# A change to a kernel

A Trainium2 kernel in Tile. Each change is traced through the code before it is run; then its result is given, and at the end why.

## The kernel

This version passes the check below.

~~~python
from contextlib import ExitStack
import concourse.bass as bass
import concourse.tile as tile
from concourse import mybir
from concourse._compat import with_exitstack
from concourse.bass import ds, ts
from concourse.masks import make_identity
F32 = mybir.dt.float32
I32 = mybir.dt.int32
AF = mybir.ActivationFunctionType
ALU = mybir.AluOpType
AX = mybir.AxisListType
SCALING = 32.0 / 16.0
@with_exitstack
def kernel_body(
    ctx: ExitStack,
    tc: tile.TileContext,
    xq: bass.AP,
    xr: bass.AP,
    ids: bass.AP,
    wq: bass.AP,
    bq: bass.AP,
    base_b: bass.AP,
    ar: bass.AP,
    router_b: bass.AP,
    bT: bass.AP,
    emap: bass.AP,
    outq: bass.AP,
):
    nc = tc.nc
    P = 128
    B = ids.shape[1]
    S = 256
    KC = 8
    KH = 4
    OH = 512
    NA = wq.shape[0]
    N = emap.shape[1]
    ER = bT.shape[0]
    E = (N + 1) // 2
    R = ER // E
    GB = 4
    NTT = S // P
    assert ER == P and E == 8 and B % GB == 0
    const = ctx.enter_context(tc.tile_pool(name="const", bufs=1))
    ypool = ctx.enter_context(tc.tile_pool(name="y", bufs=1))
    wpool = ctx.enter_context(tc.tile_pool(name="w", bufs=8))
    dram = ctx.enter_context(
        tc.tile_pool(name="scratch", bufs=1, space=bass.MemoryType.DRAM)
    )
    NS = 4
    left_raw = dram.tile([7, P, NS, 4 * P], F32, name="left_raw")
    left_sum = dram.tile([7, P, NS, 3 * P], F32, name="left_sum")
    ids_sb = const.tile([1, B], I32, name="ids_sb")
    nc.sync.dma_start(ids_sb, ids)
    rb = const.tile([P, N], F32, name="rb")
    nc.scalar.dma_start(rb, router_b.to_broadcast([P, N]))
    em_i = const.tile([P, N], I32, name="em_i")
    nc.scalar.dma_start(em_i, emap.to_broadcast([P, N]))
    bb = const.tile([P, KC], F32, name="bb")
    nc.scalar.dma_start(bb, base_b)
    ys = [
        ypool.tile([P, 2, 2, 2, 2, 2, S], F32, name=f"y{g}") for g in range(B // GB)
    ]
    hwTs = [const.tile([P, 2, 2, S], F32, name=f"hwT{g}") for g in range(B // GB)]
    up = const.tile([P, 3, 2, S], F32, name="up")
    upd = const.tile([P, 3, S], F32, name="upd")
    def weigh(b, route, ident, ar_sb, rpool, ps_h, ps_t):
        y = ys[b // GB]
        th, bi = b % GB // 2, b % 2
        h = rpool.tile([P, NTT, ER], F32, name="h")
        lg = rpool.tile([P, NTT, N], F32, name="lg")
        for j in range(NTT):
            ph = ps_h.tile([P, ER + N], F32, name="ph")
            for k in range(KC):
                nc.tensor.matmul(
                    ph,
                    lhsT=y[:, k // KH, th, k % KH // 2, bi, k % 2, ts(j, P)],
                    rhs=ar_sb[:, k, :],
                    start=(k == 0),
                    stop=(k == KC - 1),
                )
            nc.scalar.copy(h[:, j, :], ph[:, :ER])
            nc.vector.tensor_add(lg[:, j, :], ph[:, ER:], rb)
        mx = rpool.tile([P, NTT], F32, name="mx")
        nc.vector.tensor_reduce(mx, lg, AX.X, ALU.max)
        nc.vector.tensor_sub(lg, lg, mx.unsqueeze(2).to_broadcast([P, NTT, N]))
        ex = rpool.tile([P, NTT, N], F32, name="ex")
        nc.scalar.activation(ex, lg, AF.Exp)
        den = rpool.tile([P, NTT], F32, name="den")
        nc.vector.tensor_reduce(den, ex, AX.X, ALU.add)
        rden = rpool.tile([P, NTT], F32, name="rden")
        nc.vector.reciprocal(rden, den)
        pr = rpool.tile([P, NTT, N], F32, name="pr")
        nc.vector.tensor_mul(pr, ex, rden.unsqueeze(2).to_broadcast([P, NTT, N]))
        top = rpool.tile([P, NTT, 8], F32, name="top")
        rest = rpool.tile([P, NTT, N], F32, name="rest")
        for j in range(NTT):
            nc.vector.max(out=top[:, j, :], in_=pr[:, j, :])
            nc.vector.match_replace(
                out=rest[:, j, :],
                in_to_replace=top[:, j, :],
                in_values=pr[:, j, :],
                imm_value=0.0,
            )
        kept = rpool.tile([P, NTT, N], F32, name="kept")
        nc.vector.tensor_sub(kept, pr, rest)
        w = rpool.tile([P, NTT, E], F32, name="w")
        for j in range(NTT):
            kr = rpool.tile([P, E, N], F32, name="kr")
            nc.vector.tensor_mul(
                kr, route, kept[:, j, :].unsqueeze(1).to_broadcast([P, E, N])
            )
            nc.vector.tensor_reduce(w[:, j, :], kr, AX.X, ALU.add)
        hw = rpool.tile([P, NTT, ER], F32, name="hw")
        nc.vector.tensor_mul(
            hw.rearrange("p j (e r) -> p (j e) r", r=R),
            h.rearrange("p j (e r) -> p (j e) r", r=R),
            w.rearrange("p j e -> p (j e)").unsqueeze(2).to_broadcast([P, NTT * E, R]),
        )
        pt = ps_t.tile([P, S], F32, name="pt")
        for j in range(NTT):
            nc.tensor.transpose(pt[:, ts(j, P)], hw[:, j, :], ident)
        nc.vector.tensor_copy(hwTs[b // GB][:, th, bi, :], pt)
    with ExitStack() as phase:
        cpool = phase.enter_context(tc.tile_pool(name="c1", bufs=1))
        xpool = phase.enter_context(tc.tile_pool(name="x", bufs=2))
        tpool = phase.enter_context(tc.tile_pool(name="t", bufs=2))
        rpool = phase.enter_context(tc.tile_pool(name="route", bufs=2))
        mpool = phase.enter_context(tc.tile_pool(name="m", bufs=1))
        ps = phase.enter_context(
            tc.tile_pool(name="ps", bufs=2, space=bass.MemoryType.PSUM)
        )
        ps_h = phase.enter_context(
            tc.tile_pool(name="ps_h", bufs=1, space=bass.MemoryType.PSUM)
        )
        ps_t = phase.enter_context(
            tc.tile_pool(name="ps_t", bufs=1, space=bass.MemoryType.PSUM)
        )
        ident = cpool.tile([P, P], F32, name="ident")
        make_identity(nc, ident)
        em_f = cpool.tile([P, N], F32, name="em_f")
        nc.vector.tensor_copy(em_f, em_i)
        route = cpool.tile([P, E, N], F32, name="route")
        for e in range(E):
            nc.vector.tensor_scalar(
                route[:, e, :], em_f, float(e), SCALING, ALU.is_equal, ALU.mult
            )
        ar_sb = cpool.tile([P, KC, ER + N], F32, name="ar_sb")
        def block(acc, left, right, first, k_outer=False):
            order = [(m, k) for m in range(KH) for k in range(KH)]
            if k_outer:
                order.sort(key=lambda mk: mk[1])
            for n, (m, k) in enumerate(order):
                nc.tensor.matmul(
                    acc[:, m // 2, m % 2, :],
                    lhsT=left[:, k, ts(m, P)],
                    rhs=right[:, k, :],
                    start=(first and n == 0),
                    stop=(k == KH - 1),
                    skip_group_check=True,
                )
        spare = ys[-1].rearrange("p a b c d e t -> p (a b c d e t)")
        raw = spare[:, : 28 * P].rearrange("p (l q o) -> p l q o", l=7, q=4)
        summed = spare[:, 28 * P : 49 * P].rearrange("p (l q o) -> p l q o", l=7, q=3)
        def prepare(n):
            nc.sync.dma_start(spare[:, : 16 * P], bq[n])
            add, sub = nc.vector.tensor_add, nc.vector.tensor_sub
            add(raw[:, 4], raw[:, 3], raw[:, 2])
            sub(raw[:, 5], raw[:, 4], raw[:, 0])
            sub(raw[:, 3], raw[:, 0], raw[:, 3])
            sub(raw[:, 6], raw[:, 1], raw[:, 5])
            add(summed[:, :, 0], raw[:, :, 2], raw[:, :, 3])
            sub(summed[:, :, 1], summed[:, :, 0], raw[:, :, 0])
            sub(raw[:, :, 2], raw[:, :, 0], raw[:, :, 2])
            sub(summed[:, :, 2], raw[:, :, 1], summed[:, :, 1])
            for t, u in ((left_raw, raw), (left_sum, summed)):
                nc.sync.dma_start(
                    t[:, :, n].rearrange("l p f -> p l f"),
                    u.rearrange("p l q o -> p l (q o)"),
                )
        for b in range(B):
            x = xpool.tile([P, 2, 2, KH, P], F32, name="x")
            q = {n: wpool.tile([P, KH, OH], F32, name="wt") for n in ("a11", "a12", "a22", "a21")}
            def load_x(i, j):
                nc.sync.dma_start(
                    x[:, i, j].rearrange("p k t -> p (k t)"),
                    xq[b, :, ts(2 * i + j, KH * P)],
                )
            def load_w(name, i, parts=1):
                t, w = q[name].rearrange("p k o -> p (k o)"), KH * OH // parts
                for n in range(parts):
                    nc.sync.dma_start(
                        t[:, ts(n, w)],
                        wq[ds(adapter, 1), i, :, ts(n, w)].rearrange("e p f -> p (e f)"),
                    )
            if b == 0:
                load_x(0, 0)
            else:
                nc.sync.dma_start(x.rearrange("p i j k t -> p (i j k t)"), xq[b])
            adapter = nc.sync.value_load(ids_sb[0:1, b : b + 1], min_val=0, max_val=NA - 1)
            if b == 0:
                load_w("a11", 0, 4)
                load_x(1, 0)
                load_w("a12", 1, 4)
                load_x(0, 1)
                load_x(1, 1)
                load_w("a22", 3)
                load_w("a21", 2)
            else:
                load_w("a11", 0)
                load_w("a12", 1)
                load_w("a22", 3)
                load_w("a21", 2)
            if b == 0:
                nc.sync.dma_start(ar_sb.rearrange("p k n -> p (k n)"), ar)
                nc.sync.dma_start(up[:, :2].rearrange("p h q o -> p (h q o)"), bT)
                nc.vector.tensor_sub(up[:, 2], up[:, 0], up[:, 1])
                nc.vector.tensor_sub(upd, up[:, :, 0], up[:, :, 1])
            b11, b12, b21, b22 = x[:, 0, 0], x[:, 0, 1], x[:, 1, 0], x[:, 1, 1]
            t1 = tpool.tile([P, KH, P], F32, name="t1")
            nc.vector.tensor_sub(t1, b12, b11)
            t2 = tpool.tile([P, KH, P], F32, name="t2")
            nc.vector.tensor_sub(t2, b22, t1)
            t4 = tpool.tile([P, KH, P], F32, name="t4")
            nc.vector.tensor_sub(t4, b21, t2)
            nc.vector.tensor_sub(b12, b22, b12)
            a11, a12, a21, a22 = q["a11"], q["a12"], q["a21"], q["a22"]
            s1 = wpool.tile([P, KH, OH], F32, name="wt")
            nc.vector.tensor_add(s1, a21, a22)
            s2 = wpool.tile([P, KH, OH], F32, name="wt")
            nc.vector.tensor_sub(s2, s1, a11)
            nc.vector.tensor_sub(a21, a11, a21)
            s4 = wpool.tile([P, KH, OH], F32, name="wt")
            nc.vector.tensor_sub(s4, a12, s2)
            def out(oh, th):
                return ys[b // GB][:, oh, b % GB // 2, :, b % 2, :, ts(th, P)]
            pa = ps.tile([P, 2, 2, P], F32, name="pa")
            pb = ps.tile([P, 2, 2, P], F32, name="pb")
            pc = ps.tile([P, 2, 2, P], F32, name="pc")
            m1 = mpool.tile([P, 2, 2, P], F32, name="m1")
            u2 = mpool.tile([P, 2, 2, P], F32, name="u2")
            m5 = mpool.tile([P, 2, 2, P], F32, name="m5")
            block(pa, a11, b11, True, b == 0)
            nc.scalar.copy(m1, pa)
            block(pb, a12, b21, True, b == 0)
            nc.vector.tensor_add(out(0, 0), pb, m1)
            if b == 0:
                pd = ps.tile([P, 2, 2, P], F32, name="pb")
                block(pd, a22, t4, True)
                nc.scalar.copy(out(1, 0), pd)
            block(pc, s1, t1, True)
            nc.scalar.copy(m5, pc)
            block(pa, s2, t2, False)
            nc.scalar.copy(u2, pa)
            block(pc, s4, b22, False)
            nc.vector.tensor_add(out(0, 1), pc, u2)
            block(pa, a21, b12, False)
            nc.vector.tensor_add(out(1, 1), pa, m5)
            if b > 0:
                weigh(b - 1, route, ident, ar_sb, rpool, ps_h, ps_t)
            if b == 0:
                nc.vector.tensor_add(out(1, 0), pa, out(1, 0))
            else:
                block(pa, a22, t4, False)
                nc.scalar.copy(out(1, 0), pa)
            if b < NS:
                prepare(b)
        weigh(B - 1, route, ident, ar_sb, rpool, ps_h, ps_t)
    with ExitStack() as phase:
        tpool = phase.enter_context(tc.tile_pool(name="t2", bufs=1))
        lpool = phase.enter_context(tc.tile_pool(name="l2", bufs=8))
        mpool = phase.enter_context(tc.tile_pool(name="m2", bufs=1))
        qpool = phase.enter_context(tc.tile_pool(name="q2", bufs=6))
        xpool = phase.enter_context(tc.tile_pool(name="x2", bufs=3))
        ps = phase.enter_context(
            tc.tile_pool(name="ps", bufs=2, space=bass.MemoryType.PSUM)
        )
        def block(acc, left, right, first, up=None, hw=None):
            for mi in range(2):
                for k in range(2):
                    nc.tensor.matmul(
                        acc[:, mi, :],
                        lhsT=left[:, 2 * k + mi, :],
                        rhs=right[:, k, :],
                        start=(first and mi == 0 and k == 0),
                        stop=(up is None and k == 1),
                        skip_group_check=True,
                    )
                if up is not None:
                    nc.tensor.matmul(
                        acc[:, mi, :],
                        lhsT=up[:, ts(mi, P)],
                        rhs=hw,
                        start=False,
                        stop=True,
                        skip_group_check=True,
                    )
        def product(left, right, base, into, u=None, hw=None):
            ra = wpool.tile([P, NS, 4 * P], F32, name="wt")
            nc.sync.dma_start(
                ra.rearrange("p s f -> p (s f)"), left_raw[left].rearrange("p s f -> p (s f)")
            )
            su = wpool.tile([P, NS, 3 * P], F32, name="wt")
            nc.sync.dma_start(
                su.rearrange("p s f -> p (s f)"), left_sum[left].rearrange("p s f -> p (s f)")
            )
            a11, a12, s3, a22 = (ra[:, :, ts(n, P)] for n in range(4))
            s1, s2, s4 = (su[:, :, ts(n, P)] for n in range(3))
            b11, b12, b21, b22 = right[:, 0, 0], right[:, 0, 1], right[:, 1, 0], right[:, 1, 1]
            def minus(x, y):
                t = lpool.tile([P, 2, S], F32, name="lt")
                nc.vector.tensor_sub(t, x, y)
                return t
            t1 = minus(b12, b11)
            t2 = minus(b22, t1)
            t3 = minus(b22, b12)
            t4 = minus(b21, t2)
            def take(dst, acc, i, j):
                if base is None:
                    nc.scalar.copy(dst, acc)
                else:
                    nc.vector.tensor_add(dst, acc, base(i, j))
            def term(i, j):
                if u is None:
                    return ()
                if (i, j) == (0, 1):
                    return upd[:, u, :], hw[:, 1, :]
                return up[:, u, i, :], hw[:, j, :]
            pa = ps.tile([P, 2, S], F32, name="pa")
            pb = ps.tile([P, 2, S], F32, name="pb")
            pc = ps.tile([P, 2, S], F32, name="pc")
            c11, c12, c21, c22 = into(0, 0), into(0, 1), into(1, 0), into(1, 1)
            block(pa, a11, b11, True)
            take(c11, pa, 0, 0)
            block(pc, s1, t1, True, *term(1, 1))
            take(c22, pc, 1, 1)
            block(pa, s2, t2, False)
            take(c12, pa, 0, 1)
            block(pb, a12, b21, True, *term(0, 0))
            nc.vector.tensor_add(c11, pb, c11)
            yield 0, 0, c11
            block(pa, s3, t3, False)
            nc.vector.tensor_add(c22, pa, c22)
            yield 1, 1, c22
            block(pc, s4, b22, False, *term(0, 1))
            nc.vector.tensor_add(c12, pc, c12)
            yield 0, 1, c12
            block(pa, a22, t4, False, *term(1, 0))
            take(c21, pa, 1, 0)
            yield 1, 0, c21
        def fresh(i, j):
            return qpool.tile([P, 2, S], F32, name="q")
        for g in range(B // GB):
            y, hw = ys[g], hwTs[g]
            def finish(oh, th, i, j, q):
                n = ((g * 2 + oh) * 2 + th) * 4 + 2 * i + j
                xt = xpool.tile([P, 2, S], F32, name="xt")
                nc.sync.dma_start(xt.rearrange("p m t -> p (m t)"), xr[n])
                for mi in range(2):
                    c = oh * KH + 2 * i + mi
                    nc.vector.scalar_tensor_tensor(
                        q[:, mi], xt[:, mi], bb[:, c : c + 1], q[:, mi], ALU.add, ALU.add
                    )
                nc.sync.dma_start(outq[n], q.rearrange("p m t -> p (m t)"))
            def flat(t):
                return t.rearrange("p i j k o -> p (i j k o)")
            b11, b12, b21, b22 = y[:, 0, 0], y[:, 0, 1], y[:, 1, 0], y[:, 1, 1]
            u = mpool.tile([P, 2, 2, 2, S], F32, name="u")
            v = mpool.tile([P, 2, 2, 2, S], F32, name="v")
            def at(t):
                return lambda i, j: t[:, i, j]
            for _ in product(0, b11, None, at(u)):
                pass
            for r in product(1, b21, at(u), fresh, 0, hw[:, 0]):
                finish(0, 0, *r)
            nc.vector.tensor_sub(flat(b11), flat(b12), flat(b11))
            t2 = tpool.tile([P, 2, 2, 2, S], F32, name="t2")
            nc.vector.tensor_sub(flat(t2), flat(b22), flat(b11))
            for _ in product(5, t2, at(u), at(u)):
                pass
            for _ in product(4, b11, at(u), at(v), 1, hw[:, 1]):
                pass
            for r in product(6, b22, at(v), fresh, 2, hw[:, 1]):
                finish(0, 1, *r)
            nc.vector.tensor_sub(flat(b12), flat(b22), flat(b12))
            for i, j, q in product(3, b12, None, fresh):
                nc.vector.tensor_add(u[:, i, j], u[:, i, j], q)
                nc.vector.tensor_add(q, v[:, i, j], q)
                finish(1, 1, i, j, q)
            nc.vector.tensor_sub(flat(b21), flat(b21), flat(t2))
            for r in product(2, b21, at(u), fresh, 1, hw[:, 0]):
                finish(1, 0, *r)
def kernel(**inputs):
    import numpy as _np
    import concourse.bacc as _bacc
    import concourse.tile as _tile
    from concourse import mybir as _mybir
    from concourse.bass_utils import run_bass_kernel_spmd as _run
    a = {name: _np.asarray(v) for name, v in inputs.items()}
    x = a["x"]
    nb, ns, d = x.shape
    down = a["L0_ffn_A"].reshape(-1, d)
    up = a["L0_ffn_B"].transpose(0, 2, 1).reshape(-1, d)
    both = _np.concatenate([down, a["L0_ffn_router_W"]], axis=0).T
    def quarters(w):
        w = w.reshape(-1, 2, d // 2, 2, d // 256, 128).transpose(0, 1, 3, 5, 4, 2)
        return w.reshape(-1, 4, 128, d // 256 * (d // 2))
    base = a["L0_ffn_base_W"].reshape(2, 2, 2, 128, 2, 2, 2, 128)
    base = base.transpose(6, 2, 7, 0, 4, 1, 5, 3).reshape(4, 128, 4, -1)
    base = base[:, :, [0, 1, 3, 2]]
    laid = {
        "xq": x.reshape(nb, 2, 128, 2, d // 256, 128)
        .transpose(0, 5, 3, 1, 4, 2)
        .reshape(nb, 128, -1),
        "xr": x.reshape(nb // 4, 2, 2, ns, 2, 2, 2, 128)
        .transpose(0, 4, 1, 5, 2, 7, 6, 3)
        .reshape(nb // 4 * 16, 128, -1),
        "ids": a["itok_B_3_7"].reshape(1, nb),
        "wq": quarters(a["L0_cond_weight"]),
        "bq": base.reshape(4, 128, -1),
        "base_b": a["L0_ffn_base_b"].reshape(d // 128, 128).T,
        "ar": both.reshape(d // 128, 128, -1).transpose(1, 0, 2).reshape(128, -1),
        "router_b": a["L0_ffn_router_b"].reshape(1, -1),
        "bT": up,
        "emap": a["L0_ffn_expert_map"].reshape(1, -1),
    }
    nc = _bacc.Bacc("TRN2", target_bir_lowering=False, num_devices=1)
    arrays, args = {}, []
    for name, v in laid.items():
        v = _np.ascontiguousarray(v)
        arrays[f"in_{name}_dram"] = v
        args.append(
            nc.dram_tensor(
                f"in_{name}_dram", v.shape, _mybir.dt.from_np(v.dtype), kind="ExternalInput"
            ).ap()
        )
    shape = laid["xr"].shape
    args.append(nc.dram_tensor("out_0_dram", shape, F32, kind="ExternalOutput").ap())
    with _tile.TileContext(nc) as tc:
        kernel_body(tc, *args)
    r = _run(nc, [arrays], core_ids=[0])
    got = r.results[0]["out_0_dram"]
    got = got.reshape(nb // 4, 2, 2, 2, 2, 128, 2, ns).transpose(0, 2, 4, 7, 1, 3, 6, 5)
    return _np.ascontiguousarray(got).reshape(nb, ns, d)
~~~

## The check

Each version is built for the chip and then run in the instruction-level simulator with its race detector on. The run must end, and the outputs must be finite and agree with the reference within bounds. A version can fail by a data race, a semaphore race, a deadlock, NaN or inf, wrong values, a read of memory that it has not written, or a refusal by the build. The simulator fills memory that was never written with NaN and refuses most reads of bytes that still belong to an earlier tile. Tile gives a tile its slot at its first write; tiles of one tag take their slots in the order in which the code first writes them, while other ready work may be reordered; a deadlock over slots is found when the kernel is built. The race detector takes semaphore waits and drains, with what follows from them, as order. Queue order serves between TensorE's matmuls and transposes, except in the row-tile case below; on another engine it does not order a compute instruction's write after an earlier compute instruction's read, whatever the distance. It also counts as data races, when nothing orders them, two engines on one PSUM bank and 32-partition quadrant, reads included; two matmuls from different row tiles of one tiling mode into one bank and quadrant; and two Pool instructions in which different Q7 cores both read or both write the same 16 partitions, the cores being counted from each operand's start partition. A wait on an engine's compute instruction covers its earlier compute instructions. Most reads of SBUF or PSUM bytes last written under another tensor's name are refused, padding included.

## Change 1, to the kernel above

~~~diff
--- before.py
+++ after.py
@@ -65,7 +65,7 @@
     hwTs = [const.tile([P, 2, 2, S], F32, name=f"hwT{g}") for g in range(B // GB)]
     up = const.tile([P, 3, 2, S], F32, name="up")
     upd = const.tile([P, 3, S], F32, name="upd")
-    def weigh(b, route, ident, ar_sb, rpool, ps_h, ps_t):
+    def project(b, ar_sb, rpool, ps_h):
         y = ys[b // GB]
         th, bi = b % GB // 2, b % 2
         h = rpool.tile([P, NTT, ER], F32, name="h")
@@ -87,6 +87,8 @@
         nc.vector.tensor_sub(lg, lg, mx.unsqueeze(2).to_broadcast([P, NTT, N]))
         ex = rpool.tile([P, NTT, N], F32, name="ex")
         nc.scalar.activation(ex, lg, AF.Exp)
+        return h, ex
+    def weigh(h, ex, route, rpool):
         den = rpool.tile([P, NTT], F32, name="den")
         nc.vector.tensor_reduce(den, ex, AX.X, ALU.add)
         rden = rpool.tile([P, NTT], F32, name="rden")
@@ -97,6 +99,7 @@
         rest = rpool.tile([P, NTT, N], F32, name="rest")
         for j in range(NTT):
             nc.vector.max(out=top[:, j, :], in_=pr[:, j, :])
+        for j in range(NTT):
             nc.vector.match_replace(
                 out=rest[:, j, :],
                 in_to_replace=top[:, j, :],
@@ -118,16 +121,19 @@
             h.rearrange("p j (e r) -> p (j e) r", r=R),
             w.rearrange("p j e -> p (j e)").unsqueeze(2).to_broadcast([P, NTT * E, R]),
         )
+        return hw
+    def turn(b, hw, ident, ps_t):
         pt = ps_t.tile([P, S], F32, name="pt")
         for j in range(NTT):
             nc.tensor.transpose(pt[:, ts(j, P)], hw[:, j, :], ident)
-        nc.vector.tensor_copy(hwTs[b // GB][:, th, bi, :], pt)
+        nc.scalar.copy(hwTs[b // GB][:, b % GB // 2, b % 2, :], pt)
     with ExitStack() as phase:
         cpool = phase.enter_context(tc.tile_pool(name="c1", bufs=1))
         xpool = phase.enter_context(tc.tile_pool(name="x", bufs=2))
         tpool = phase.enter_context(tc.tile_pool(name="t", bufs=2))
         rpool = phase.enter_context(tc.tile_pool(name="route", bufs=2))
         mpool = phase.enter_context(tc.tile_pool(name="m", bufs=1))
+        prep = phase.enter_context(tc.tile_pool(name="prep", bufs=1))
         ps = phase.enter_context(
             tc.tile_pool(name="ps", bufs=2, space=bass.MemoryType.PSUM)
         )
@@ -160,34 +166,43 @@
                     stop=(k == KH - 1),
                     skip_group_check=True,
                 )
-        spare = ys[-1].rearrange("p a b c d e t -> p (a b c d e t)")
-        raw = spare[:, : 28 * P].rearrange("p (l q o) -> p l q o", l=7, q=4)
-        summed = spare[:, 28 * P : 49 * P].rearrange("p (l q o) -> p l q o", l=7, q=3)
+        spare = prep.tile([P, 28, P], F32, name="spare")
+        def prepare_load(n):
+            blocks = 12 if n < NS else 16
+            nc.sync.dma_start(
+                spare[:, :blocks].rearrange("p q o -> p (q o)"),
+                bq[n % NS, :, : blocks * P],
+            )
         def prepare(n):
-            nc.sync.dma_start(spare[:, : 16 * P], bq[n])
             add, sub = nc.vector.tensor_add, nc.vector.tensor_sub
-            add(raw[:, 4], raw[:, 3], raw[:, 2])
-            sub(raw[:, 5], raw[:, 4], raw[:, 0])
-            sub(raw[:, 3], raw[:, 0], raw[:, 3])
-            sub(raw[:, 6], raw[:, 1], raw[:, 5])
+            ls = 3 if n < NS else 4
+            raw = spare[:, : 4 * ls].rearrange("p (l q) o -> p l q o", l=ls)
+            summed = spare[:, 4 * ls : 7 * ls].rearrange("p (l q) o -> p l q o", l=ls)
+            if ls == 4:
+                add(raw[:, 2], raw[:, 3], raw[:, 2])
+                sub(raw[:, 3], raw[:, 0], raw[:, 3])
+                sub(raw[:, 0], raw[:, 2], raw[:, 0])
+                sub(raw[:, 1], raw[:, 1], raw[:, 0])
             add(summed[:, :, 0], raw[:, :, 2], raw[:, :, 3])
             sub(summed[:, :, 1], summed[:, :, 0], raw[:, :, 0])
             sub(raw[:, :, 2], raw[:, :, 0], raw[:, :, 2])
             sub(summed[:, :, 2], raw[:, :, 1], summed[:, :, 1])
+            lo = 3 if ls == 4 else 0
             for t, u in ((left_raw, raw), (left_sum, summed)):
                 nc.sync.dma_start(
-                    t[:, :, n].rearrange("l p f -> p l f"),
+                    t[lo : lo + ls, :, n % NS].rearrange("l p f -> p l f"),
                     u.rearrange("p l q o -> p l (q o)"),
                 )
-        for b in range(B):
+        def load(b):
             x = xpool.tile([P, 2, 2, KH, P], F32, name="x")
-            q = {n: wpool.tile([P, KH, OH], F32, name="wt") for n in ("a11", "a12", "a22", "a21")}
+            q = {}
             def load_x(i, j):
                 nc.sync.dma_start(
                     x[:, i, j].rearrange("p k t -> p (k t)"),
                     xq[b, :, ts(2 * i + j, KH * P)],
                 )
             def load_w(name, i, parts=1):
+                q[name] = wpool.tile([P, KH, OH], F32, name="wt")
                 t, w = q[name].rearrange("p k o -> p (k o)"), KH * OH // parts
                 for n in range(parts):
                     nc.sync.dma_start(
@@ -205,18 +220,13 @@
                 load_w("a12", 1, 4)
                 load_x(0, 1)
                 load_x(1, 1)
-                load_w("a22", 3)
-                load_w("a21", 2)
             else:
                 load_w("a11", 0)
                 load_w("a12", 1)
-                load_w("a22", 3)
-                load_w("a21", 2)
-            if b == 0:
-                nc.sync.dma_start(ar_sb.rearrange("p k n -> p (k n)"), ar)
-                nc.sync.dma_start(up[:, :2].rearrange("p h q o -> p (h q o)"), bT)
-                nc.vector.tensor_sub(up[:, 2], up[:, 0], up[:, 1])
-                nc.vector.tensor_sub(upd, up[:, :, 0], up[:, :, 1])
+            load_w("a22", 3)
+            load_w("a21", 2)
+            return x, q
+        def turns(x):
             b11, b12, b21, b22 = x[:, 0, 0], x[:, 0, 1], x[:, 1, 0], x[:, 1, 1]
             t1 = tpool.tile([P, KH, P], F32, name="t1")
             nc.vector.tensor_sub(t1, b12, b11)
@@ -225,48 +235,94 @@
             t4 = tpool.tile([P, KH, P], F32, name="t4")
             nc.vector.tensor_sub(t4, b21, t2)
             nc.vector.tensor_sub(b12, b22, b12)
-            a11, a12, a21, a22 = q["a11"], q["a12"], q["a21"], q["a22"]
-            s1 = wpool.tile([P, KH, OH], F32, name="wt")
-            nc.vector.tensor_add(s1, a21, a22)
-            s2 = wpool.tile([P, KH, OH], F32, name="wt")
-            nc.vector.tensor_sub(s2, s1, a11)
-            nc.vector.tensor_sub(a21, a11, a21)
-            s4 = wpool.tile([P, KH, OH], F32, name="wt")
-            nc.vector.tensor_sub(s4, a12, s2)
+            return t1, t2, t4
+        def first_sum(q):
+            q["s1"] = wpool.tile([P, KH, OH], F32, name="wt")
+            nc.vector.tensor_add(q["s1"], q["a21"], q["a22"])
+        def other_sums(q):
+            q["s2"] = wpool.tile([P, KH, OH], F32, name="wt")
+            nc.vector.tensor_sub(q["s2"], q["s1"], q["a11"])
+            if q is first:
+                q["s4"] = wpool.tile([P, KH, OH], F32, name="wt")
+                nc.vector.tensor_sub(q["s4"], q["a12"], q["s2"])
+                nc.vector.tensor_sub(q["a21"], q["a11"], q["a21"])
+            else:
+                nc.vector.tensor_sub(q["a21"], q["a11"], q["a21"])
+                q["s4"] = wpool.tile([P, KH, OH], F32, name="wt")
+                nc.vector.tensor_sub(q["s4"], q["a12"], q["s2"])
+        EN = mybir.EngineType
+        phase.enter_context(
+            tc.manual_schedule(engines={EN.PE, EN.DVE, EN.Activation, EN.SP})
+        )
+        x, q = load(0)
+        first = q
+        nc.sync.dma_start(ar_sb.rearrange("p k n -> p (k n)"), ar)
+        t1, t2, t4 = turns(x)
+        first_sum(q)
+        other_sums(q)
+        waiting = None
+        for b in range(B):
+            last = b == B - 1
             def out(oh, th):
                 return ys[b // GB][:, oh, b % GB // 2, :, b % 2, :, ts(th, P)]
+            b11, b12, b21, b22 = x[:, 0, 0], x[:, 0, 1], x[:, 1, 0], x[:, 1, 1]
+            if not last:
+                x, nq = load(b + 1)
+            if b > 0:
+                prepare(b - 1)
+            prepare_load(b)
+            if b == 1:
+                nc.sync.dma_start(up[:, :2].rearrange("p h q o -> p (h q o)"), bT)
             pa = ps.tile([P, 2, 2, P], F32, name="pa")
             pb = ps.tile([P, 2, 2, P], F32, name="pb")
             pc = ps.tile([P, 2, 2, P], F32, name="pc")
             m1 = mpool.tile([P, 2, 2, P], F32, name="m1")
             u2 = mpool.tile([P, 2, 2, P], F32, name="u2")
             m5 = mpool.tile([P, 2, 2, P], F32, name="m5")
-            block(pa, a11, b11, True, b == 0)
+            block(pa, q["a11"], b11, True, b == 0)
             nc.scalar.copy(m1, pa)
-            block(pb, a12, b21, True, b == 0)
+            if waiting:
+                turn(*waiting, ident, ps_t)
+            block(pb, q["a12"], b21, True, b == 0)
             nc.vector.tensor_add(out(0, 0), pb, m1)
             if b == 0:
                 pd = ps.tile([P, 2, 2, P], F32, name="pb")
-                block(pd, a22, t4, True)
+                block(pd, q["a22"], t4, True)
                 nc.scalar.copy(out(1, 0), pd)
-            block(pc, s1, t1, True)
+            if not last:
+                nt1, nt2, nt4 = turns(x)
+            block(pc, q["s1"], t1, True)
             nc.scalar.copy(m5, pc)
-            block(pa, s2, t2, False)
+            block(pa, q["s2"], t2, False)
             nc.scalar.copy(u2, pa)
-            block(pc, s4, b22, False)
-            nc.vector.tensor_add(out(0, 1), pc, u2)
-            block(pa, a21, b12, False)
-            nc.vector.tensor_add(out(1, 1), pa, m5)
             if b > 0:
-                weigh(b - 1, route, ident, ar_sb, rpool, ps_h, ps_t)
+                h, ex = project(b - 1, ar_sb, rpool, ps_h)
+            if last:
+                prepare(b)
+            else:
+                first_sum(nq)
             if b == 0:
+                block(pc, q["s4"], b22, False)
+                block(pa, q["a21"], b12, False)
+                nc.vector.tensor_add(out(1, 1), pa, m5)
                 nc.vector.tensor_add(out(1, 0), pa, out(1, 0))
             else:
-                block(pa, a22, t4, False)
+                block(pa, q["a21"], b12, False)
+                nc.vector.tensor_add(out(1, 1), pa, m5)
+                waiting = b - 1, weigh(h, ex, route, rpool)
+                block(pc, q["s4"], b22, False)
+                block(pa, q["a22"], t4, False)
                 nc.scalar.copy(out(1, 0), pa)
-            if b < NS:
-                prepare(b)
-        weigh(B - 1, route, ident, ar_sb, rpool, ps_h, ps_t)
+            if not last:
+                other_sums(nq)
+                q, t1, t2, t4 = nq, nt1, nt2, nt4
+            nc.vector.tensor_add(out(0, 1), pc, u2)
+            if b == 1:
+                nc.vector.tensor_sub(up[:, 2], up[:, 0], up[:, 1])
+                nc.vector.tensor_sub(upd, up[:, :, 0], up[:, :, 1])
+        turn(*waiting, ident, ps_t)
+        h, ex = project(B - 1, ar_sb, rpool, ps_h)
+        turn(B - 1, weigh(h, ex, route, rpool), ident, ps_t)
     with ExitStack() as phase:
         tpool = phase.enter_context(tc.tile_pool(name="t2", bufs=1))
         lpool = phase.enter_context(tc.tile_pool(name="l2", bufs=8))
@@ -377,14 +433,14 @@
             nc.vector.tensor_sub(flat(b11), flat(b12), flat(b11))
             t2 = tpool.tile([P, 2, 2, 2, S], F32, name="t2")
             nc.vector.tensor_sub(flat(t2), flat(b22), flat(b11))
-            for _ in product(5, t2, at(u), at(u)):
+            for _ in product(3, t2, at(u), at(u)):
                 pass
-            for _ in product(4, b11, at(u), at(v), 1, hw[:, 1]):
+            for _ in product(5, b11, at(u), at(v), 1, hw[:, 1]):
                 pass
-            for r in product(6, b22, at(v), fresh, 2, hw[:, 1]):
+            for r in product(4, b22, at(v), fresh, 2, hw[:, 1]):
                 finish(0, 1, *r)
             nc.vector.tensor_sub(flat(b12), flat(b22), flat(b12))
-            for i, j, q in product(3, b12, None, fresh):
+            for i, j, q in product(6, b12, None, fresh):
                 nc.vector.tensor_add(u[:, i, j], u[:, i, j], q)
                 nc.vector.tensor_add(q, v[:, i, j], q)
                 finish(1, 1, i, j, q)
~~~

### Trace

1. Hunks in order.
 - `weigh` is split into `project` (ph, h, lg, mx, ex), `weigh` (returns hw) and `turn` (pt, hwTs, now a ScalarE copy). The max and match_replace loops are separated.
 - Pool `prep` is added. `spare` moves out of `ys[-1]` into `[P, 28, P]`.
 - `prepare` is split over n = 0..B-1, with 3 or 4 left operands per call.
 - `load`, `turns`, `first_sum` and `other_sums` become functions. Weight tiles are created in `load_w`.
 - `tc.manual_schedule` fixes the order on PE, DVE, Activation and SP. The loop is software-pipelined by one batch.
 - The `product` indices 3..6 are permuted.

2. B. The old code kept `spare` in `ys[-1]` and called `prepare` for b < 4. `ys[-1]` is still unused at b < 4 only if there are two or more groups, and two groups mean B = 8. The new `prepare` runs at b = 1..7 with n = 0..6, plus `prepare(b)` at the last trip, n = 7. Calls 0..3 write rows 0..2 of `left_raw` and `left_sum` for all four NS columns. Calls 4..7 write rows 3..6. With B = 8 every row and column has a writer before the second phase.

3. Is the permutation right? The host order `[0, 1, 3, 2]` loads a11, a12, a22, a21 into raw 0..3. For ls = 4, raw2 becomes a21+a22 (s1), raw3 becomes a11-a21 (s3), raw0 becomes s1-a11 (s2), and raw1 becomes a12-s2 (s4). Each source is read before it is overwritten: raw3 is used as a21 before its own subtraction, and raw0 as a11 before its own. With lo = 3, the rows are 3=s2, 4=s4, 5=s1, 6=s3. The old rows were 5=s2, 6=s4, 4=s1, 3=s3. The diff maps product 5→3, 4→5, 6→4, 3→6, which agrees. Rows 0, 1, 2 stay a11, a12, a22.

4. `spare` bounds. For ls = 4, raw covers blocks 0..15 and summed 16..27. For ls = 3 they cover 0..11 and 12..20. The load fills 16 or 12 blocks, and `summed` is written before it is read. The next `prepare_load` overwrites a region whose stores come earlier on SP. Tile tracks the write-after-read on `spare` and places the wait.

5. Space, in bytes per partition (counted with N = 16, the most that `E == 8` allows).
 - const: 8192 hwT + 6144 up + 3072 upd + 192 small = 17600.
 - y 65536, w 65536. Running total 148672.
 - c1: 512+64+512+4608 = 5696. x 16384. t 12288.
 - route: 2 × 3424 = 6848. m 6144. prep 14336.
 - Total 210368. The Trainium skill's SBUF page gives about 208 KiB usable after the DMA scratch, 212992. That leaves about 2,500. The second phase, 208064, is unchanged.

 PSUM: pa, pb, pc with two slots each, plus ph and pt, make 8 banks.

6. The riskiest place is tag `wt`, 8 slots, 7 tiles per batch, under a fixed order. Trip b = 0: batch 0 holds 7 slots. `load(1)` takes the free one for a11, and needs three more for a12, a22, a21; `first_sum(nq)` needs a fourth. Releases on PE's way: a11 after the first pa block, a12 after pb, a22 after pd, s1 after `block(pc, q["s1"], t1, True)`. Their DVE readers all ran in the prologue. None of these blocks waits on a DVE instruction behind `first_sum`.

7. Middle trip, b = 1. a22 is now freed only by the last block. That block writes pa and must wait for `tensor_add(out(1, 1), pa, m5)`, which stands after `first_sum(nq)` on DVE. Does `first_sum` need a22's slot? One slot is free, and a11, a12, s1, s2 are released by the pa, pb, pc, pa blocks, all before `project`. That makes five slots for four loads and s1. If slots rotated strictly by tile number, a21 of batch 2 would wait on a22 of batch 1 and close a cycle. Tile allocates from a pool of freed slots, so it takes the slot of s1 instead.

8. `other_sums(nq)` at b = 1 needs two more, for s2 and s4. PE runs a21, then s4, before the a22 block. The a21 block needs only u2's copy, and the s4 block only m5's copy; both are ScalarE work already ahead. The a22 block's need, the `out(1, 1)` add, stands before `other_sums`. `tensor_add(out(0, 1), pc, u2)` comes after `other_sums` and nothing earlier waits on it. At the end a22's slot is free, so trip 2 starts with one free slot again and trips 2..6 repeat this. Trip 7 loads nothing.

9. Other cross-engine waits. From trip 2 on, ScalarE runs m1, turn copy, m5, u2, h copies, exp, `out(1, 0)` copy. Exp waits on DVE's subtraction in `project`, which precedes `first_sum`. PE's second ph group waits for a ScalarE copy and a DVE add, both reached: DVE's preceding `turns(x)` needs the x DMA, first in `load(b + 1)`, and the slots of x, t1, t2 and t4 that were last used at b-1. On SP, `load(b+1)` waits only for PE releases, then `prepare(b-1)`'s stores wait for DVE's first work of the trip. The DMA feeding that work was issued the trip before. At b = 7, `prepare(7)` follows its load, which follows `prepare(6)`'s stores. No cycle appears.

10. Arithmetic of the loop. b11..b22 are bound from x before `x, nq = load(b + 1)` rebinds it; q and t1..t4 change at the end. Moving pc's s4 block after pa's a21 block changes no sum, because the accumulators are in separate banks. pa's `start` falls only on its first matmul, so the later blocks add. At b = 0, out(1, 0) is pd plus pa after a21, as before. In `other_sums` both orders read a12, s2, a11 and the old a21 correctly, and s1 has already read a21.

11. `waiting` holds (b-1, hw). The turn at trip b handles batch b-2; after the loop it handles 6, then 7. Each hwT column is written once. hw and h have two slots and one is pending at most. `project(b-1)` reads ys after the late `out(0, 1)` add through a tracked dependency.

12. New operands. `nc.scalar.copy` from PSUM fp32 to SBUF is legal. Does the new copy share pt's bank with another engine? Only PE writes it, and Tile orders the two. `up` is loaded at b = 1, and `up[:, 2]` and `upd` are computed at the end of that trip, long before the second phase. `match_replace` reads top written for both j.

13. Weighing. Indices, values and data flow agree. The tightest facts are about 2,500 bytes of SBUF and the `wt` slots at trip 1, where `block(pa, s2, t2)` releases exactly the slot that `first_sum` needs. What remains is the builder's treatment of slots under `manual_schedule`, which no printed line shows. The forecast is a pass; a deadlock over slots is the nearest alternative.

Verdict before the run: it passes the check (chance of passing: 80 in 100).

### Result

The version passed the check. It also gave the right result on a Trainium2 chip.

## Why change 1 passed

A near version deadlocked:

~~~text
DeadlockException: Deadlock detected!
Tile wt_225 (needed by I-226, InstTensorTensor from kernel.py::241) is waiting for a slot of tag 'wt' (without tag= or offset=, a tile's tag is its name) of pool 'w' (bufs=8); all of that tag's slots are held by wt_140, wt_146, wt_153, wt_155, wt_176, wt_178, wt_180, wt_182.
Tile x_333 (needed by I-334, InstDMACopy from kernel.py::215) is waiting for a slot of tag 'x' (without tag= or offset=, a tile's tag is its name) of pool 'x' (bufs=2); all of that tag's slots are held by x_129, x_165.
If the tiles on a line above must be live at the same time, raise bufs= for their tag or give some of them another tag.
[cut]
~~~

From that version to this one:

~~~diff
--- before.py
+++ after.py
@@ -259,4 +259,6 @@
         nc.sync.dma_start(ar_sb.rearrange("p k n -> p (k n)"), ar)
         t1, t2, t4 = turns(x)
+        first_sum(q)
+        other_sums(q)
         waiting = None
         for b in range(B):
@@ -285,6 +287,4 @@
             nc.vector.tensor_add(out(0, 0), pb, m1)
             if b == 0:
-                first_sum(q)
-                other_sums(q)
                 pd = ps.tile([P, 2, 2, P], F32, name="pb")
                 block(pd, q["a22"], t4, True)
~~~

The place most easily broken is tag `wt`: 8 slots, 7 tiles per batch, first written in code order. In this version `first_sum(q)` and `other_sums(q)` stand in the prologue, directly after `t1, t2, t4 = turns(x)`. Batch 0 therefore has its seven slots (four loads, s1, s2, s4) before `x, nq = load(b + 1)` asks for any. That load takes the eighth; its other three tiles and `first_sum(nq)` reuse slots that PE frees through the blocks on a11, a12, a22, s1 and s2, whose DVE readers all stand in the prologue.

The near version ran both calls inside trip 0, after `load(b + 1)`. Four loads of batch 0 and four of batch 1 filled all eight slots. The message shows this: wt_225, needed by InstTensorTensor I-226, batch 0's s1 as the ninth `wt` tile in first-write order, waits while eight `wt` tiles hold the tag. None of batch 0's four could be freed: s1 reads a21 and a22, s2 reads a11, and s4 reads a12, and all these stand at or behind the waiting instruction. Batch 1's four are read only later. The x_333 line is likely a consequence: batch 2's x waits for a slot held by the two earlier batches.

The rule comes from the checker's statement on first writes; the message confirms the outcome.

The trace in hindsight. The forecast was right. Step 6 decided it: "batch 0 holds 7 slots" and "Their DVE readers all ran in the prologue" name the protection that the near version lacked.

Step 9, "`load(b+1)` waits only for PE releases", is false: a slot is released after all its accessors, including the DVE reads in `other_sums` and `turns`. Here those stand in an earlier trip or the prologue, so no cycle follows.

The recounts hold: 210368 bytes at N = 16, about 2,500 left, 8 banks, five slots for four loads and s1 at trip 1, and the row permutation.

Step 2's B = 8 and step 5's N = 16 rest on shapes not printed. Step 7's slot choice and step 13 rest on assumed builder behaviour; the pass settles that no slot deadlock occurs. Strict rotation was not run.

To carry over. When a software-pipelined loop moves the next batch's loads ahead, count the tag's slots in first-write order. Check that every tile the current batch still needs has its slot before the prefetch, or that some held tile can be freed without the waiting instruction.
